# A change to a kernel

A Trainium2 kernel in raw Bass for eight cores. Each change is traced through the code before it is run; then its result is given, and at the end why.

## The inputs

The reference program's inputs, by name, type and shape, before any split over the cores:

~~~text
L0_attn_x: float32 [16, 256, 256]
L0_attn_Wq: float32 [256, 2048]
L0_attn_bq: float32 [2048]
L0_attn_Wk: float32 [256, 128]
L0_attn_bk: float32 [128]
L0_attn_Wv: float32 [256, 128]
L0_attn_bv: float32 [128]
L0_attn_Wo: float32 [2048, 256]
L0_attn_bo: float32 [256]
L0_ffn_SU_ug: float32 [256]
L0_ffn_SU_dp: float32 [1024]
L0_ffn_Wscale_ug: float32 [2048]
L0_ffn_Wscale_dp: float32 [256]
L0_ffn_W_up: float32 [1024, 256]
L0_ffn_W_gate: float32 [1024, 256]
L0_ffn_W_down: float32 [256, 1024]
L1_attn_Wqkv: float32 [256, 768]
L1_attn_Wo: float32 [256, 256]
L1_ffn_W_up: float32 [1024, 256]
L1_ffn_W_gate: float32 [1024, 256]
L1_ffn_W_down: float32 [256, 1024]
L2_attn_Wc: float32 [256, 64]
L2_attn_bc: float32 [64]
L2_attn_Wcq: float32 [64, 256]
L2_attn_bcq: float32 [256]
L2_attn_Wqr: float32 [64, 128]
L2_attn_bqr: float32 [128]
L2_attn_Wckv: float32 [256, 64]
L2_attn_bckv: float32 [64]
L2_attn_Wck: float32 [64, 256]
L2_attn_bck: float32 [256]
L2_attn_Wkr: float32 [256, 128]
L2_attn_bkr: float32 [128]
L2_attn_Wv: float32 [64, 256]
L2_attn_bv: float32 [256]
L2_attn_Wo: float32 [256, 256]
L2_attn_bo: float32 [256]
L2_ffn_w1: float32 [704, 256]
L2_ffn_w2: float32 [704, 256]
L2_ffn_w3: float32 [256, 704]
L3_attn_wq: float32 [256, 256]
L3_attn_wk: float32 [64, 256]
L3_attn_wv: float32 [64, 256]
L3_attn_wo: float32 [256, 256]
L3_ffn_lut: float32 [16]
L3_ffn_gate_idx: int32 [688, 256]
L3_ffn_up_idx: int32 [688, 256]
L3_ffn_down_idx: int32 [256, 688]
~~~

## The kernel

This version passes the check below. Parts that the changes do not touch are left out, as marked.

~~~python
from contextlib import ExitStack
from dataclasses import dataclass, field
from typing import Callable
import numpy as np
import concourse.bass as bass
import concourse.mybir as mybir
from concourse.alu_op_type import AluOpType as ALU
F32 = mybir.dt.float32
F32R = mybir.dt.float32r
BF16 = mybir.dt.bfloat16
I32 = mybir.dt.int32
U8 = mybir.dt.uint8
ACT = mybir.ActivationFunctionType
AX = mybir.AxisListType
P = 128
# ... lines 16 to 19 left out
DIM = 256
# ... lines 21 to 48 left out
    def sb(self, name, shape, dt=F32):
        if self.room is not None:
            return self.room.take(*shape[1:], dt=dt, name=name)
        return self.ctx.enter_context(self.nc.sbuf_tensor(f"{self.name}_{name}", shape, dt))
    def sem(self, name):
        self.sems.append(self.pool.take(f"{self.name}_{name}"))
        return self.sems[-1]
class Region:
    def __init__(self, ap):
        self.ap, self.taken = ap, 0
    def take(self, *shape, dt=F32):
        size = int(np.prod(shape))
        view = self.ap[:, self.taken:self.taken + size]
        self.taken += size
        assert self.taken <= self.ap.shape[1], (self.taken, self.ap.shape)
# ... lines 64 to 68 left out
        return view.rearrange(f"p ({' '.join(axes)}) -> p {' '.join(axes)}", **dict(zip(axes, shape)))
# ... lines 70 to 90 left out
def bring(order, stage, steps, behind):
    taken = [(stage, step, k) for step, k in steps]
    for step in taken:
        order.remove(step)
    at = order.index(behind) + 1
    order[at:at] = taken
def perform(nc, stages, order):
    def play(steps):
        for stage, step, k in order:
            if step in steps[stage]:
                steps[stage][step](k)
# ... lines 102 to 136 left out
class SplitWeights(Preparation):
    def __init__(self, nc, m, name, pieces, plain=(), ring=2, after=None, raw=None, within=None, start=0):
        self.nc, self.pieces, self.plain, self.RING, self.after, self.within, self.start = nc, pieces, plain, ring, after, within, start
        widest = max(int(np.prod(source.shape[1:])) for source, _, _ in pieces)
        self.raw = m.sb(f"{name}_raw", [P, self.RING, widest]) if raw is None else raw
        self.loaded = [m.sem(f"{name}_loaded{i}") for i in range(self.RING)]
        self.plain_loaded = m.sem(f"{name}_plain_loaded")
        self.hi_done, self.lo_done = m.sem(f"{name}_hi_done"), m.sem(f"{name}_lo_done")
    def raw_of(self, i):
        chunks, outputs = self.pieces[i][0].shape[1:]
        return self.raw[:, i % self.RING, 0:chunks * outputs].rearrange("p (a b) -> p a b", b=outputs)
    def load(self, sp, i):
        if i >= self.RING:
            sp.wait_ge(self.lo_done, i + 1 - self.RING)
        sp.dma_start(self.raw_of(i), self.pieces[i][0]).then_inc(self.loaded[i % self.RING], 16)
# ... lines 152 to 157 left out
    def round_hi(self, act, i):
        if i == 0 and self.after is not None:
            self.after(act)
        act.wait_ge(self.loaded[i % self.RING], 16 * (i // self.RING + 1))
# ... lines 162 to 187 left out
class OpeningWeights(SplitWeights):
    def __init__(self, nc, m, name, pieces, raws, transfers, biases):
        self.nc, self.pieces, self.raws, self.transfers, self.plain, self.after = nc, pieces, raws, transfers, [biases], None
        self.loaded = [m.sem(f"{name}_loaded{n}") for n in range(len(transfers))]
        self.transfer_of = {piece: n for n, (_, _, of) in enumerate(transfers) for piece in of}
# ... lines 193 to 196 left out
    def load(self, eng, n):
        target, source, _ = self.transfers[n]
        eng.dma_start(target, source).then_inc(self.loaded[n], 16)
    def round_hi(self, act, i):
        act.wait_ge(self.loaded[self.transfer_of[i]], 16)
        self.nc.scalar.copy(self.pieces[i][1], self.raw_of(i)).then_inc(self.hi_done, 1)
class AbsoluteSums(Preparation):
    RING = 3
    def __init__(self, m, name, matrices, raw, sums, after):
        self.halves, self.raw, self.sums, self.after = [], raw, sums, after
# ... lines 207 to 209 left out
        self.loaded = [m.sem(f"{name}_loaded{i}") for i in range(self.RING)]
# ... lines 211 to 214 left out
        eng.wait_ge(self.summed, len(self.halves))
    def load(self, sp):
        self.after(sp)
        for k, source in enumerate(self.halves):
            if k >= self.RING:
                sp.wait_ge(self.summed, k + 1 - self.RING)
            sp.dma_start(self.raw_of(k), source).then_inc(self.loaded[k % self.RING], 16)
    def vector(self, dve, slot, slots):
        first, within = 5, 18
        for k in share(slot - first, within, len(self.halves)) if first <= slot < first + within else ():
            dve.wait_ge(self.loaded[k % self.RING], 16 * (k // self.RING + 1))
            dve.tensor_reduce(self.sums[:, k:k + 1], self.raw_of(k), AX.X, ALU.add,
                              apply_absolute_value=True).then_inc(self.summed, 1)
class TernaryScales(Preparation):
    def __init__(self, m, name, counts, sums, sums_ready, scales, halves, total):
        self.counts, self.sums, self.sums_ready, self.scales, self.halves, self.total = counts, sums, sums_ready, scales, halves, total
        self.ones = m.sb(f"{name}_ones", [P, P])
        self.both = m.sb(f"{name}_both", [P, len(counts)])
        self.set_up, self.totalled, self.added = m.sem(f"{name}_set_up"), m.sem(f"{name}_totalled"), m.sem(f"{name}_added")
        self.scaled, self.halved = m.sem(f"{name}_scaled"), m.sem(f"{name}_halved")
    def tensor(self, pe, slot, slots):
        if slot == 1:
            self.sums_ready(pe)
            pe.wait_ge(self.set_up, 1)
            pe.matmul(self.total, self.ones[:], self.sums, start=True, stop=True).then_inc(self.totalled, 1)
    def vector(self, dve, slot, slots):
        if slot == 0:
            dve.memset(self.ones[:], 1.0).then_inc(self.set_up, 1)
        if slot == 2:
            dve.wait_ge(self.totalled, 1)
            by_matrix = self.total.rearrange("p (k two) -> p k two", two=2)
            dve.tensor_reduce(self.both[:], by_matrix, AX.X, ALU.add).then_inc(self.added, 1)
            dve.wait_ge(self.added, 1)
            for k, count in enumerate(self.counts):
                dve.tensor_scalar(self.scales[:, k:k + 1], self.both[:, k:k + 1], 1.0 / count, QUANT_EPS,
                                  ALU.mult, ALU.add).then_inc(self.scaled, 1)
            dve.wait_ge(self.scaled, len(self.counts))
            for sign, factor in enumerate((0.5, -0.5)):
                dve.tensor_scalar(self.halves[:, sign], self.scales, factor, None, ALU.mult).then_inc(self.halved, 1)
        if slot == slots - 1:
            dve.wait_ge(self.halved, 2)
class TernaryWeights(Preparation):
    RING = 2
    def __init__(self, m, name, matrices, raw, below, after):
        self.matrices, self.raw, self.below, self.after = matrices, raw, below, after
        self.loaded = [m.sem(f"{name}_loaded{i}") for i in range(self.RING)]
        self.compared, self.done = m.sem(f"{name}_compared"), m.sem(f"{name}_done")
        self.count = 2 * len(matrices)
    def columns(self, i):
        size = int(np.prod(self.matrices[i // 2][0].shape[1:])) // 2
        return size, slice(i % 2 * size, (i % 2 + 1) * size)
    def sync(self, sp, slot, slots):
        if slot == 0:
            self.after(sp)
        for i in share(slot, slots, self.count):
            size, columns = self.columns(i)
            if i >= self.RING:
                sp.wait_ge(self.done, i + 1 - self.RING)
            sp.dma_start(self.raw[:, i % self.RING, 0:size], flat(self.matrices[i // 2][0])[:, columns]).then_inc(
                self.loaded[i % self.RING], 16)
    def vector(self, dve, slot, slots):
        for i in share(slot, slots, self.count):
            _, ternary, half, minus_half = self.matrices[i // 2]
            size, columns = self.columns(i)
            raw, below = self.raw[:, i % self.RING, 0:size], self.below[:, i % self.RING, 0:size]
            dve.wait_ge(self.loaded[i % self.RING], 16 * (i // self.RING + 1))
            if i >= self.RING:
                dve.wait_ge(self.done, i + 1 - self.RING)
            dve.tensor_scalar(below, raw, minus_half, None, ALU.is_lt).then_inc(self.compared, 1)
            dve.wait_ge(self.compared, i + 1)
            dve.scalar_tensor_tensor(out=ternary[:, columns], in0=raw, scalar=half, in1=below, op0=ALU.is_gt,
                                     op1=ALU.subtract).then_inc(self.done, 1)
        if slot == slots - 1:
# ... lines 288 to 321 stand in the diff
        self.until = 0
    def begin(self, fraction):
        at, self.until = self.until, round(fraction * self.count)
# ... lines 325 to 357 stand in the diff
                       (self.xb, self.xa, 2), (x0, self.xb, 3))[k]
        if k in (2, 5, 6):
            dve.wait_ge(self.merged, 7 * c + k)
# ... lines 361 to 392 stand in the diff
                pool.wait_ge(self.lut_loaded, 16)
# ... lines 394 to 404 stand in the diff
                pool.dma_start(self.chunks[c - 2][1], self.x0[c % 2]).then_inc(self.stored[c % 2], 16)
    def wait_stored(self, eng, chunks):
        for parity, stored in enumerate(self.stored):
            eng.wait_ge(stored, 16 * len(range(parity, chunks, 2)))
class LookUpSpan(Preparation):
    def __init__(self, look_up, at, until):
        self.look_up, self.at, self.until = look_up, at, until
    def due(self, slot, slots):
        return [divmod(self.at + n, 8) for n in share(slot, early(slots), self.until - self.at)] if slot < early(slots) else []
    def scalar(self, act, slot, slots):
        self.look_up.scalar(act, self.due(slot, slots))
    def vector(self, dve, slot, slots):
        self.look_up.vector(dve, self.due(slot, slots))
    def gpsimd(self, pool, slot, slots):
        self.look_up.gpsimd(pool, self.due(slot, slots))
class Beside:
    def __init__(self, *preparations):
        self.preparations = preparations
    def sync(self, sp, slot, slots):
        for p in self.preparations:
            p.sync(sp, slot, slots)
    def tensor(self, pe, slot, slots):
        for p in self.preparations:
            p.tensor(pe, slot, slots)
    def scalar(self, act, slot, slots):
        for p in self.preparations:
            p.scalar(act, slot, slots)
    def vector(self, dve, slot, slots):
        for p in self.preparations:
            p.vector(dve, slot, slots)
    def gpsimd(self, pool, slot, slots):
        for p in self.preparations:
            p.gpsimd(pool, slot, slots)
class Norm:
    def __init__(self, m, consts, x_all):
        self.z = m.sb("z", [P, 2, TILES, DIM])
        self.stats = m.sb("stats", [P, 2, TILES, 6])
        self.mean_var = m.sb("mean_var", [P, 2, TILES, 2])
        self.rstd = m.sb("rstd", [P, 2, TILES, 1])
        self.minus_half = consts["minus_half"]
        self.eps = consts["eps"]
        self.z_ready, self.var_eps_ready = m.sem("z_ready"), m.sem("var_eps_ready")
        self.measured = m.sem("measured")
        self.rstd_ready, self.y_ready = m.sem("rstd_ready"), m.sem("y_ready")
        self.x_all = x_all
    def add_and_measure(self, dve, n, sublayer_out, x_res, factor=None):
        par = n % 2
        wait(dve, self.y_ready, TILES, n, -TILES)
        if factor is None:
            dve.tensor_tensor(self.z[:, par], sublayer_out, x_res, ALU.add).then_inc(self.z_ready, 1)
        else:
            dve.scalar_tensor_tensor(out=self.z[:, par], in0=sublayer_out, scalar=factor, in1=x_res,
                                     op0=ALU.mult, op1=ALU.add).then_inc(self.z_ready, 1)
        dve.wait_ge(self.z_ready, n + 1)
        for t in range(TILES):
            dve.bn_stats(self.stats[:, par, t], self.z[:, par, t]).then_inc(self.measured, 1)
        dve.wait_ge(self.measured, 3 * TILES * n + TILES)
        for t in range(TILES):
            dve.bn_aggr(self.mean_var[:, par, t], self.stats[:, par, t]).then_inc(self.measured, 2)
    def invert_root(self, pool, n):
        par = n % 2
        pool.wait_ge(self.measured, 3 * TILES * (n + 1))
        rstd = self.rstd[:, par, :, 0]
        wait(pool, self.y_ready, TILES, n, -TILES)
        pool.tensor_tensor(rstd, self.mean_var[:, par, :, 1], self.eps, ALU.add).then_inc(self.var_eps_ready, 1)
        pool.wait_ge(self.var_eps_ready, n + 1)
        pool.tensor_tensor(rstd, rstd, self.minus_half, ALU.pow).then_inc(self.rstd_ready, 1)
    def normalise(self, dve, n):
        par = n % 2
        dve.wait_ge(self.rstd_ready, n + 1)
        for t in range(TILES):
            dve.tensor_scalar(self.x_all[:, n % SEQS, t], self.z[:, par, t], self.mean_var[:, par, t, 0:1], self.rstd[:, par, t],
# ... lines 477 to 479 left out
    def store(self, sp, n, target, stored):
        self.wait_y(sp, n)
        sp.dma_start(target, self.x_all[:, n % SEQS]).then_inc(stored, 16)
# ... lines 483 to 500 left out
def of_chunk(scale, m):
    return scale[:, m:m + 1] if scale.shape[1] > 1 else scale[:]
H_RING = 3
def ffn_stage(nc, m_, i, turned, norm, bank, handed_over, hidden, w, act_func, act_scale=None, mul_scale=None, down_scale=None,
              x_to=None, stored=None, beside=Beside(), hidden_ready=None, down_ready=None):
# ... lines 506 to 538 left out
    def sync(sp):
        def besides(n):
            beside.sync(sp, n, SLOTS)
        def store(b):
            if x_to is not None:
                norm.store(sp, first + b, x_to(b), stored)
                if b == SEQS - 1:
                    sp.wait_ge(stored, 16 * SEQS)
        return {"beside": besides, "normalise": store}
    def tensor(pe):
# ... lines 549 to 552 left out
        def hidden_sides(n):
# ... lines 554 to 561 left out
            for side, weights in enumerate((w["act"], w["mul"])):
# ... lines 563 to 585 left out
    def scalar(act):
        def x_split(b):
            turned.to_hi(act, nc, first - SEQS + b, bank(X_BANKS[b]))
        def activate(n):
            act.wait_ge(sides_ready, n + 1)
            wait(act, h32_ready, 1, n, -1)
            nc.scalar.activation(acted[:, n % 2], pH(n)[:, 0], act_func,
                                 scale=1.0 if act_scale is None else of_chunk(act_scale, n % M)).then_inc(acted_ready, 1)
# ... lines 594 to 600 left out
    def vector(dve):
        def x_split(b):
            turned.to_lo(dve, first - SEQS + b, bank(X_BANKS[b]))
        def multiply(n):
# ... lines 605 to 607 left out
            if mul_scale is None:
                step = dve.tensor_tensor(h32[:, n % 2], side, acted[:, n % 2], ALU.mult)
            else:
                step = dve.scalar_tensor_tensor(out=h32[:, n % 2], in0=side, scalar=of_chunk(mul_scale, n % M),
# ... lines 612 to 635 left out
class FoldSources:
    FACTORS = ("signs_in", "signs_hidden", "act_scale", "mul_scale", "down_scale")
    def __init__(self, m, arrays, prefix, raw_region, factors, H):
        self.raw, taken = {}, 0
        self.shape = {n: arrays[f"{prefix}_{n}"].shape[1:] for n in FFN_MATRICES}
        for n, shape in self.shape.items():
            size = int(np.prod(shape))
            self.raw[n] = raw_region[:, taken:taken + size]
            taken += size
# ... lines 645 to 647 left out
        self.factor = {n: self.factors[:, int(end - count):int(end)] for n, count, end in zip(self.FACTORS, counts, ends)}
        self.loaded = {n: m.sem(f"{prefix}_{n}_loaded") for n in FFN_MATRICES + ("factors", "H")}
        self.transfers = [("factors", self.factors[:], arrays[f"{prefix}_factors"]), ("H", self.H[:], arrays["hadamard"])]
        self.transfers += [(n, self.raw[n], flat(arrays[f"{prefix}_{n}"])) for n in FFN_MATRICES]
    def load(self, sp):
        for n, target, source in self.transfers:
            sp.dma_start(target, source).then_inc(self.loaded[n], 16)
    def wait(self, eng, n):
        eng.wait_ge(self.loaded[n], 16)
def fold_stage(nc, m_, sources, w, ring, ring_free):
# ... lines 658 to 662 left out
    folded, folded_hi, folded_lo = m_.sem("folded"), m_.sem("folded_hi"), m_.sem("folded_lo")
    signs = {"act": sources.factor["signs_in"], "mul": sources.factor["signs_in"], "down": sources.factor["signs_hidden"]}
    steps = []
    for n in ("down", "act", "mul"):
        chunks, outputs = sources.shape[n]
        for i in range(chunks):
            for first in range(0, outputs, 512):
                steps.append((n, i, first, min(512, outputs - first)))
    begins = {n: [s for s, step in enumerate(steps) if step[0] == n][0] for n in FFN_MATRICES}
    PAIRINGS = ("down1", "down2", "down4", "act", "mul")
    schedule = [("scale", "factors"), ("scale", "down")] + [("cross", n) for n in PAIRINGS] + [("fold", s) for s in range(len(steps))]
    def cross(eng, target, source, n, distance):
        pairs = dict(two=2, r=distance * sources.shape[n][1])
        to, of = target.rearrange("p (g two r) -> p g two r", **pairs), source.rearrange("p (g two r) -> p g two r", **pairs)
        eng.tensor_tensor(to[:, :, 0], of[:, :, 0], of[:, :, 1], ALU.add).then_inc(paired, 1)
        eng.tensor_tensor(to[:, :, 1], of[:, :, 0], of[:, :, 1], ALU.subtract).then_inc(paired, 1)
    def tensor(pe):
        def fold(s):
            n, i, first, count = steps[s]
            if s == 0:
                sources.wait(pe, "H")
            if s < RING:
                pe.wait_ge(*ring_free)
            else:
                pe.wait_ge(folded_lo, s + 1 - RING)
            if s == begins[n]:
                pe.wait_ge(paired, 2 * (PAIRINGS.index("down4" if n == "down" else n) + 1))
            at = i * sources.shape[n][1] + first
            pe.matmul(ring[s % RING][:, 0:count], sources.H[:], crossed[n][:, at:at + count], start=True, stop=True).then_inc(folded, 1)
        return {"fold": fold}
    def scalar(act):
        def fold(s):
            n, i, first, count = steps[s]
            if s == 0:
                act.wait_ge(factors_scaled, 3)
            act.wait_ge(folded, s + 1)
            nc.scalar.activation(w[n][:, HI, i, first:first + count], ring[s % RING][:, 0:count], ACT.Identity,
                                 scale=signs[n][:, i:i + 1]).then_inc(folded_hi, 1)
        return {"fold": fold}
    def vector(dve):
        def scale(what):
# ... lines 704 to 713 left out
            chunks, outputs = sources.shape["down"]
            by_output = dict(a=chunks, b=outputs)
            dve.tensor_tensor(one.rearrange("p (a b) -> p a b", **by_output), sources.raw["down"].rearrange("p (a b) -> p a b", **by_output),
                              sources.factor["down_scale"].unsqueeze(1).to_broadcast([P, chunks, outputs]), ALU.mult).then_inc(down_scaled, 1)
        def fold(s):
            n, i, first, count = steps[s]
            dve.wait_ge(folded_hi, s + 1)
            dve.scalar_tensor_tensor(out=w[n][:, LO, i, first:first + count], in0=ring[s % RING][:, 0:count],
                                     scalar=signs[n][:, i:i + 1], in1=f32(w[n][:, HI, i, first:first + count]),
                                     op0=ALU.mult, op1=ALU.subtract).then_inc(folded_lo, 1)
        return {"scale": scale, "fold": fold}
    def gpsimd(pool):
        def pairing(n):
# ... lines 727 to 739 left out
            else:
                sources.wait(pool, "mul")
                pool.wait_ge(folded, begins["act"])
# ... lines 743 to 745 left out
    return stage, (folded_lo, len(steps))
QUAD = 32
PROB_PAIRS = 4
def heads_stage(nc, m_, i, turned_x, norm, bank, handed_over, consts, heads, kv_heads, dims, scale, w, split, rope, rooms, causal=False, beside=Beside()):
    SLOT = P // (4 if 3 * dims + 1 <= QUAD else 2)
# ... lines 751 to 817 left out
    turn_count = {turn: n + 1 for n, turn in enumerate(turns)}
# ... lines 819 to 854 left out
    set_up, first_tile_read = m_.sem("set_up"), m_.sem("first_tile_read")
# ... lines 856 to 870 left out
        waits = left.get(number)
# ... lines 872 to 876 left out
    for step, k in schedule:
        if step == "turn":
            number, waits = place(step, k, turn_count[k] - 1)
            bank_of[k], waits_of[k] = bank(number), waits
            left[number] = [(turn_copied, turn_count[k])] + ([(k_copied, k_order.index(k) + 1)] if k[0] == "k" else [])
# ... lines 882 to 901 left out
    def tensor(pe):
# ... lines 903 to 935 left out
        def turn(k):
            which, s, i = k
            for taken in waits_of[k]:
                pe.wait_ge(*taken)
# ... lines 940 to 943 left out
            if turn_count[k] == 1:
                pe.wait_ge(set_up, 3)
# ... lines 946 to 951 left out
        def add_mask(to, mask):
            return pe.matmul(to, consts["ident_bf16"], mask.unsqueeze(1).to_broadcast([P, 2, P]), start=False, stop=True,
                             skip_group_check=True)
        def scores(p):
# ... lines 956 to 962 left out
            if p < 2:
                for taken in (0, 1, 2) if causal else (2 * p, 2 * p + 1):
                    if taken in handed_over:
                        pe.wait_ge(*handed_over[taken])
            if p >= 2:
                pe.wait_ge(max_ready, p - 1)
            for t, (_, start, end) in reversed(list(enumerate(spans))):
# ... lines 970 to 976 left out
        def scoresT(p):
# ... lines 978 to 992 left out
            else:
                for t, (at, start, end) in enumerate(spans_T):
                    for n, (b, j) in enumerate(pair):
# ... lines 996 to 1002 left out
        def values(n):
# ... lines 1004 to 1011 left out
            for t, (at, start, end) in enumerate(spans_T):
                for g, (b, j) in enumerate(four):
# ... lines 1014 to 1018 left out
        def unstack(n):
            for taken in waits_of[n]:
                pe.wait_ge(*taken)
# ... lines 1022 to 1048 left out
    def scalar(act):
        def x_split(s):
            turned_x.to_hi(act, nc, first_n - SEQS + s, X_BANKS[s])
        def values_in(s):
            if s == 0:
                act.wait_ge(set_up, 3)
# ... lines 1055 to 1065 left out
        def turn(k):
# ... lines 1067 to 1071 left out
            if turn_count[k] == 1:
                act.wait_ge(set_up, 4)
# ... lines 1074 to 1078 left out
        def exponentials(p):
# ... lines 1080 to 1082 left out
            nc.scalar.activation(probs[:, p % PROB_PAIRS], home_T(p)[:, :, 0:WIDTH], ACT.Exp, scale=scale).then_inc(probs_ready, 1)
# ... lines 1084 to 1098 left out
    def vector(dve):
# ... lines 1100 to 1117 left out
        def turn(k):
# ... lines 1119 to 1122 left out
            if turn_count[k] == 1:
                dve.wait_ge(set_up, 4)
# ... lines 1125 to 1137 left out
        def maxima(p):
            s, b, first = of_pair(p)
            if p == 0:
                dve.wait_ge(set_up, 3)
            dve.wait_ge(scores_ready, p + 1)
            column = b * P + first * SLOT + GUARD
            to = f32(q_pad)[:, s, :, column:column + SLOT + 1:SLOT]
            if causal:
                for t in range(TILES):
                    dve.tensor_reduce(to[:, t], of_tile(p, t), AX.X, ALU.max, negate=True).then_inc((first_tile_read, max_ready)[t], 1)
            else:
                dve.tensor_reduce(to, pS[p % 2][:].rearrange("p t (j q) -> p t j q", j=2), AX.X, ALU.max,
                                  negate=True).then_inc(max_ready, 1)
        def divide(n):
# ... lines 1152 to 1156 left out
            to = o[:, s].rearrange("p t (a h d) -> p a t h d", h=4, d=dims)[:, first // 4:first // 4 + 2]
            for half in range(2):
                last = dve.tensor_tensor(to[:, half], quads[:, 2 * half:2 * half + 2, :, 0:dims],
# ... lines 1160 to 1173 left out
    def gpsimd(pool):
        def set_pads(_):
            norm.wait_y(pool, first_n - SEQS)
            split.all_split(pool)
            pool.memset(f32(k_pad).rearrange("p s t (h e) -> p (s t h) e", e=SLOT)[:, :, GUARD:SLOT], 1.0).then_inc(set_up, 1)
            pool.memset(f32(q_pad).rearrange("p s t (h e) -> p (s t h) e", e=SLOT)[:, :, GUARD:SLOT], 0.0).then_inc(set_up, 1)
            pool.memset(v.rearrange("p s t h e -> p (s t h) e")[:, :, dims:QUAD], 1.0).then_inc(set_up, 1)
        def clear_others(_):
            pool.wait_ge(*handed_over[3])
            pool.memset(f32(kT).rearrange("p r b j q -> p (r b j q)"), 0.0).then_inc(set_up, 1)
# ... lines 1184 to 1196 left out
SCORE_RING = 3
REDUCED = 4
def token_stage(nc, m_, i, turned_x, norm, bank, handed_over, consts, heads, nope, rope, scale, w, split, kept, shared, big, beside=Beside()):
# ... lines 1200 to 1208 left out
    schedule = [("set_up", 0), ("turn_x", 0), ("x_split", 0), ("latents", 0), ("bias_residual", 0), ("project", 0), ("rotate", 0),
# ... lines 1210 to 1238 left out
    set_up, bias_hi, bias_lo, res_biased = m_.sem("set_up"), m_.sem("bias_hi"), m_.sem("bias_lo"), m_.sem("res_biased")
# ... lines 1240 to 1253 left out
    def tensor(pe):
# ... lines 1255 to 1269 left out
        def project(n):
# ... lines 1271 to 1273 left out
            if n == 0:
                pe.wait_ge(set_up, 1)
# ... lines 1276 to 1344 left out
    def scalar(act):
# ... lines 1346 to 1350 left out
        def latents(s):
            act.wait_ge(lat_ready, s + 1)
            nc.scalar.activation(lat[:, HI, s], pX[s][:, 0:TOK], ACT.Identity, bias=kept["latent_bias"]).then_inc(lat_hi, 1)
# ... lines 1354 to 1358 left out
        def exponentials(n):
# ... lines 1360 to 1362 left out
            nc.scalar.activation(probs[:, n % 2], shifted[:, n % 2], ACT.Exp, scale=scale).then_inc(probs_ready, 1)
# ... lines 1364 to 1366 left out
        return {"set_up": set_biases, "x_split": x_split, "latents": latents, "project": copy_q, "exp": exponentials, "gather": values_hi}
    def vector(dve):
# ... lines 1369 to 1387 left out
        def products(n, k):
# ... lines 1389 to 1395 left out
            to = score_prod[:, (2 * n + k) % SCORE_RING].rearrange("p d (i j) -> p d i j", i=heads)
            dve.tensor_tensor(to, k_plain[:, dims].unsqueeze(2).to_broadcast([P, CHUNK, heads, heads]),
# ... lines 1398 to 1420 left out
        def weighted(n, k):
# ... lines 1422 to 1427 left out
            to = value_prod[:, k].rearrange("p j (i d) -> p j i d", i=heads)
            dve.tensor_tensor(to, v[:, others].unsqueeze(2).to_broadcast([P, CHUNK, heads, nope]),
# ... lines 1430 to 1453 left out
    def gpsimd(pool):
# ... lines 1455 to 1465 left out
        def rope_products(n):
# ... lines 1467 to 1470 left out
            for half in range(2):
                dims = slice(CHUNK // 2 * half, CHUNK // 2 * (half + 1))
                to = prod_rope[:, n % 2, dims].rearrange("p d (i j) -> p d i j", i=heads)
                pool.tensor_tensor(to, q[:, dims].unsqueeze(3).to_broadcast([P, CHUNK // 2, heads, heads]),
# ... lines 1475 to 1478 left out
        def set_rows(_):
            split.all_plain(pool)
            pool.memset(f32(ones_rows[:]), 1.0).then_inc(set_up, 1)
            pool.wait_ge(set_up, 1)
# ... lines 1483 to 1495 left out
        return {"set_up": set_rows, "rotate": turn_rotated, "bias_residual": bias_residual, "measure": measure, "prepare": prepare}
# ... lines 1497 to 1502 left out
class Sequence:
# ... lines 1504 to 1506 left out
    def ordinal(self, key, b):
# ... lines 1508 to 1510 left out
        if isinstance(body, int):
            before = sum(len(present(at)) for at in range(-1, body))
            return before + present(body).index(key) + 1
        before = len(present(-1)) + len(present(0)) + (body - 1) * len(self.keys)
        return before + [k for k, _ in self.keys].index(key) + 1
def wide_stage(nc, m_, i, norm, bank, consts, x_loaded, heads, scale, w, bias, split, rooms, beside=Beside(), load_ahead=()):
# ... lines 1517 to 1545 left out
    def split_at(slot):
        return [piece for piece, at in enumerate(SPLIT_SLOTS) if at == slot]
# ... lines 1548 to 1550 left out
    for b in range(-1, SEQS + 2):
        for at, (step, h) in enumerate(schedule):
# ... lines 1553 to 1574 left out
    set_up, v_cleared, res_biased = m_.sem("set_up"), m_.sem("v_cleared"), m_.sem("res_biased")
# ... lines 1576 to 1590 left out
    def tensor(pe):
# ... lines 1592 to 1704 left out
        def start(_):
            pe.wait_ge(set_up, 2)
            consts["loaded"](pe)
        return {"start": start, "turn_x": turn_x, "k": k_, "v": v_, "q": q_, "scores": scores, "scoresT": scoresT, "values": values,
                "turn_out": turn_out, "out": out, "turn_max": turn_max}
    def scalar(act):
# ... lines 1711 to 1722 left out
        def k_hi(k):
# ... lines 1724 to 1728 left out
            nc.scalar.activation(kT[:, par, HI], bank_q_of(("k", 0), b)[:, 0], ACT.Identity, bias=bias["k"]).then_inc(projected_hi, 1)
        def q_hi(k):
# ... lines 1731 to 1734 left out
            nc.scalar.activation(qT[:, HI, h], bank_q_of(("q", h), b)[:, 0], ACT.Identity, bias=bias["q"][:, h:h + 1]).then_inc(projected_hi, 1)
        def exponentials(k):
# ... lines 1737 to 1740 left out
            nc.scalar.activation(probs[:, h % WIDE_PROBS], pST[h % 2], ACT.Exp, scale=scale).then_inc(probs_ready, 1)
# ... lines 1742 to 1747 left out
    def vector(dve):
# ... lines 1749 to 1766 left out
        def k_lo(k):
# ... lines 1768 to 1772 left out
            dve.scalar_tensor_tensor(out=kT[:, par, LO], in0=bank_q_of(("k", 0), b)[:, 0], scalar=bias["k"], in1=f32(kT[:, par, HI]),
                                     op0=ALU.add, op1=ALU.subtract).then_inc(emptied_q, 1)
        def q_lo(k):
# ... lines 1776 to 1778 left out
            dve.scalar_tensor_tensor(out=qT[:, LO, h], in0=bank_q_of(("q", h), b)[:, 0], scalar=bias["q"][:, h:h + 1],
                                     in1=f32(qT[:, HI, h]), op0=ALU.add, op1=ALU.subtract).then_inc(emptied_q, 1)
        def v_biased(k):
# ... lines 1782 to 1784 left out
            for t in range(TILES):
                last = dve.tensor_tensor(v[:, par, t, 0:WD], bank_q_of(("v", 0), b)[:, t, 0:WD], bias["v"], ALU.add)
# ... lines 1787 to 1819 left out
        def start(_):
            dve.memset(v[:], 0.0).then_inc(v_cleared, 1)
            dve.memset(neg_max[:], 0.0).then_inc(set_up, 1)
            dve.wait_ge(v_cleared, 1)
            dve.memset(v[:, :, :, WD:WD + 1], 1.0).then_inc(set_up, 1)
            dve.wait_ge(set_up, 2)
# ... lines 1826 to 1832 left out
    def gpsimd(pool):
        def add_bias(k):
            b, h = k
            par = b % 2
            if h == 1:
                pool.wait_ge(turned, bank_t.ordinal(("turn_x", 0), b))
                for t in range(TILES):
                    last = pool.tensor_tensor(norm.x_all[:, b, t], norm.x_all[:, b, t], bias["out"], ALU.add)
# ... lines 1841 to 1870 left out
def into_tokens(order, ffn, count, tokens, recycle):
    bring(order, recycle, [("cleared", 0)], (ffn, "down", count - 4))
    bring(order, tokens, [("set_up", 0), ("turn_x", 0)], (recycle, "cleared", 0))
# ... lines 1874 to 1876 left out
def recycle_stage(semaphores, passed, recycled):
# ... lines 1878 to 1882 left out
    def gpsimd(pool):
        def clear(_):
            for sem, value in passed:
                pool.wait_ge(sem, value)
# ... lines 1887 to 1895 left out
def constants_stage(m, c, arrays, x_all, x_loaded, lut_loaded, masks, split):
    ident_loaded, masks_loaded, filled, cast = m.sem("ident_loaded"), m.sem("masks_loaded"), m.sem("filled"), m.sem("cast")
    c["loaded"] = lambda eng: eng.wait_ge(ident_loaded, 16)
# ... lines 1899 to 1902 left out
    def sync(sp):
        def load(_):
# ... lines 1905 to 1910 left out
            sp.dma_start(c["lut"], arrays["f3_lut"]).then_inc(lut_loaded, 16)
# ... lines 1912 to 1918 left out
    def vector(dve):
# ... lines 1920 to 1922 left out
        def cast_masks(_):
            dve.tensor_copy(c["ident_bf16"], c["ident"]).then_inc(cast, 1)
            dve.wait_ge(masks_loaded, 16)
            for i, n in enumerate(("mask_qk", "mask_kq")):
# ... lines 1927 to 1936 left out
def build(nc, arrays, output, looked_up):
# ... lines 1938 to 1950 left out
    with ExitStack() as ctx:
# ... lines 1952 to 1958 left out
        lut = LookedUpWeights(m, "lut", consts["lut"], lut_loaded, [
            (flat(arrays[f"f3_{n}"])[:, first:first + LookedUpWeights.CHUNK], flat(looked_up[n])[:, first:first + LookedUpWeights.CHUNK])
            for n in looked_up for first in range(0, int(np.prod(looked_up[n].shape[1:])), LookedUpWeights.CHUNK)])
# ... lines 1962 to 1977 left out
        def ternary(mem, layer, first, raw, below, after):
            w = carve(room(OF_FFN, 6144), f"f{layer}", FFN_MATRICES, 1)
            matrices = [(arrays[f"f{layer}_{n}"], flat(w[n][:, 0]), halves[:, 0, first + k:first + k + 1],
                         halves[:, 1, first + k:first + k + 1]) for k, n in enumerate(FFN_MATRICES)]
# ... lines 1982 to 1993 left out
        bias = {n: biases[:, int(end - size):int(end)] for n, end, size in zip(("k", "q", "v", "out"), ends, (1, heads, P, DIM))}
# ... lines 1995 to 2024 left out
        a0, ring_free = wide_stage(nc, mem, 0, norm, bank, consts, x_loaded, heads, float(1 / np.sqrt(np.float32(P))), w, bias, split, rooms,
# ... lines 2026 to 2028 left out
        fold_mem = Memory(nc, ctx, "fold", room(A0_RAW, 4096, "fold_"), pool)
        fold, f0_folded = fold_stage(nc, fold_mem, f0_sources, f0_w, [bank(4), bank(5)], ring_free)
# ... lines 2031 to 2058 left out
        order = in_order(start, a0, fold, f0, a1, f1)
        for what, behind in (("down1", 1), ("down2", 3), ("down4", 5), ("act", 7)):
            bring(order, fold, [("cross", what)], (a0, "values", (1, behind)))
        bring(order, fold, [("scale", "factors"), ("scale", "down")], (a0, "values", (1, 0)))
        for n in range(8):
            bring(order, fold, [("fold", 2 * n)], (a0, "scoresT", (1, 8 + n)))
            bring(order, fold, [("fold", 2 * n + 1)], (a0, "values", (1, 7 + n)))
        bring(order, fold, [("cross", "mul")], (fold, "fold", 7))
# ... lines 2067 to 2075 left out
        f2_w, f2_ternary = ternary(a2_mem, 2, 3, lut.buffers[:, 2:6].rearrange("p (r a) b -> p r (a b)", r=2),
                                   lut.buffers[:, 6:8].bitcast(BF16), lambda eng: lut.wait_stored(eng, len(lut.chunks)))
# ... lines 2078 to 2103 left out
        f3 = ffn_stage(nc, f3_mem, 7, turned, norm, bank, a3.leaves, FFN_HIDDEN[3], f3, ACT.Silu, x_to=x_to, stored=output_stored,
# ... lines 2105 to 2110 left out
        bring(order, f2, [("hidden", 0), ("beside", 0)], (a2, "other_weighted", 3))
        bring(order, f2, [("hidden", 1), ("halves", 0), ("beside", 1)], (a2, "gather", 1))
        bring(order, f2, [("hidden", 2), ("halves", 1), ("down", 0), ("beside", 2)], (a2, "measure", 1))
        into_heads(order, f2, 12, a3)
        from_heads(order, a3, f3, ("values", 15), ("values", 15), ("divide", 7))
        perform(nc, (start, a0, fold, f0, a1, f1, recycle, a2, f2, a3, f3), order)
def chunked(w):
    w = np.pad(w, ((0, -w.shape[0] % P), (0, 0)))
    return np.ascontiguousarray(w.reshape(-1, P, w.shape[1]).transpose(1, 0, 2))
def by_chunk(vector):
    return np.ascontiguousarray(vector.reshape(-1, P).T)
def on_every_partition(vector):
    return np.ascontiguousarray(np.broadcast_to(vector, (P, vector.shape[0])))
def widened(w, columns):
    return np.pad(w, ((0, 0), (0, columns - w.shape[1])))
def rope_table(heads, dims, pair_of, negative):
    frequencies = (np.float32(1) / np.float32(10000) ** (np.arange(0, dims, 2, dtype=np.float32) / np.float32(dims))).astype(np.float32)
    angle = (np.arange(TOK, dtype=np.float32)[None] * frequencies[:, None]).astype(np.float32).astype(np.float64)
    dim = np.repeat(np.arange(dims), heads)
    cos, sin = np.cos(angle)[pair_of[dim]], np.sin(angle)[pair_of[dim]] * np.where(negative[dim], -1, 1)[:, None]
    table = np.stack([cos, sin], 1).astype(np.float32)
    return np.pad(table, ((0, P - len(table)), (0, 0), (0, 0)))
def rope_by_token(dims, pair_of, negative):
    table = rope_table(1, dims, pair_of, negative)[0:dims]
    return np.ascontiguousarray(table.reshape(dims, 2, TILES, P).transpose(3, 2, 1, 0).reshape(P, 2 * TILES, dims))
def layout(i):
    a = {"x": i["L0_attn_x"].reshape(-1, TILES, P, DIM).transpose(0, 2, 1, 3)}
    row, col = np.arange(P)[:, None], np.arange(P)[None]
    a["ident"] = (row == col).astype(np.float32)
    a["masks"] = np.stack([np.where(col > row, MASKED, 0), np.where(row > col, MASKED, 0)], 1).astype(np.float32)
    bits = np.arange(P)[:, None] & np.arange(P)
    parity = sum((bits >> k) & 1 for k in range(7)) % 2
    a["hadamard"] = (1 - 2 * parity).astype(np.float32)
    a["a0_q"] = chunked(i["L0_attn_Wq"]).reshape(P, DC, -1, QUARTET * P).transpose(0, 2, 1, 3)
    a["a0_out"] = chunked(i["L0_attn_Wo"])
    a["a0_kv"] = np.concatenate([w.reshape(P, -1) for w in (chunked(i["L0_attn_Wk"]), chunked(widened(i["L0_attn_Wv"], 2 * P)))], 1)
    a["a0_biases"] = np.concatenate([by_chunk(i["L0_attn_bk"]), by_chunk(i["L0_attn_bq"]), on_every_partition(i["L0_attn_bv"]),
                                     on_every_partition(i["L0_attn_bo"])], 1)
    a["f0_act"], a["f0_mul"], a["f0_down"] = chunked(i["L0_ffn_W_gate"].T), chunked(i["L0_ffn_W_up"].T), chunked(i["L0_ffn_W_down"].T)
    hidden = FFN_HIDDEN[0]
    a["f0_factors"] = np.concatenate([by_chunk(i["L0_ffn_SU_ug"]), by_chunk(i["L0_ffn_SU_dp"]), by_chunk(i["L0_ffn_Wscale_ug"][hidden:]),
                                      by_chunk(i["L0_ffn_Wscale_ug"][:hidden]), on_every_partition(i["L0_ffn_Wscale_dp"])], 1)
    dims = 16
    halves = (np.arange(dims) % (dims // 2), np.arange(dims) < dims // 2)
    order = (np.arange(DIM // dims)[:, None] * dims + np.concatenate([np.arange(0, dims, 2), np.arange(1, dims, 2)])).ravel()
    a["a1_sides"] = chunked(np.concatenate([i["L1_attn_Wqkv"][:, :DIM][:, order], i["L1_attn_Wqkv"][:, DIM:2 * DIM][:, order]], 1))
    a["a1_v"], a["a1_out"] = chunked(i["L1_attn_Wqkv"][:, 2 * DIM:]), chunked(i["L1_attn_Wo"])
    a["a1_rope"] = rope_by_token(dims, *halves)
    a["f1_act"], a["f1_mul"], a["f1_down"] = chunked(i["L1_ffn_W_up"].T), chunked(i["L1_ffn_W_gate"].T), chunked(i["L1_ffn_W_down"].T)
    rope_dims = 8
    half = rope_dims // 2
    a["a2_latent"] = chunked(np.concatenate([i["L2_attn_Wc"], i["L2_attn_Wckv"]], 1))
    a["a2_latent_bias"] = by_chunk(np.concatenate([i["L2_attn_bc"], i["L2_attn_bckv"]]))
    of_q = np.concatenate([i["L2_attn_Wcq"], i["L2_attn_Wqr"]], 1)
    of_kv = np.concatenate([i["L2_attn_Wck"], i["L2_attn_Wv"]], 1)
    tok = np.zeros((P, of_q.shape[1] + of_kv.shape[1]), np.float32)
    tok[0:P // 2, 0:of_q.shape[1]], tok[P // 2:P, of_q.shape[1]:] = of_q, of_kv
    a["a2_tok"], a["a2_kr"] = chunked(tok), chunked(i["L2_attn_Wkr"])
    tok_bias = np.concatenate([i["L2_attn_bcq"], i["L2_attn_bqr"], i["L2_attn_bkr"], i["L2_attn_bck"], i["L2_attn_bv"]])
    a["a2_tok_bias"] = np.zeros((P, 2 * TOK), np.float32)
    for row in range(0, P, QUAD):
        a["a2_tok_bias"][row] = tok_bias[2 * TOK * (row // (P // 2)):][0:2 * TOK]
    a["a2_out"], a["a2_out_bias"] = chunked(i["L2_attn_Wo"]), on_every_partition(i["L2_attn_bo"])
    halves = (np.arange(rope_dims) % half, np.arange(rope_dims) < half)
    a["a2_rope"] = rope_by_token(rope_dims, *halves)
    a["f2_act"], a["f2_mul"] = (chunked(widened(i[f"L2_ffn_{n}"].T, PADDED[2])) for n in ("w1", "w2"))
    a["f2_down"] = chunked(i["L2_ffn_w3"].T)
    slot = np.arange(32)
    head = 4 * (4 * (slot // 16) + slot % 4) + slot // 4 % 4
    order = (head[:, None] * rope_dims + np.arange(rope_dims)).ravel()
    a["a3_sides"] = chunked(np.concatenate([i["L3_attn_wq"].T[:, order], i["L3_attn_wk"].T], 1))
    place = np.arange(32)
# ... lines 2183 to 2189 stand in the diff
    a["f3_down"] = chunked(np.pad(i["L3_ffn_down_idx"].T, ((0, pad), (0, 0)), constant_values=0))
    return {n: np.ascontiguousarray(v) for n, v in a.items()}
def kernel(**inputs):
    import concourse.bacc as bacc
    from concourse.bass_utils import run_bass_kernel_spmd
    arrays = layout({n: np.asarray(v) for n, v in inputs.items()})
    nc = bacc.Bacc("TRN2", target_bir_lowering=False, num_devices=CORES)
    drams = {n: nc.dram_tensor(f"in_{n}", (SEQS,) + v.shape[1:] if n == "x" else v.shape, I32 if v.dtype.kind == "i" else F32, kind="ExternalInput").ap()
             for n, v in arrays.items()}
    output = nc.dram_tensor("out", (SEQS, TOK, DIM), F32, kind="ExternalOutput").ap()
    looked_up = {n: nc.dram_tensor(f"looked_up_{n}", arrays[f"f3_{n}"].shape, F32, kind="Internal").ap() for n in FFN_MATRICES}
    build(nc, drams, output, looked_up)
    shared = {f"in_{n}": v for n, v in arrays.items() if n != "x"}
    own_x = arrays["x"].reshape(CORES, SEQS, P, TILES, DIM)
    result = run_bass_kernel_spmd(nc, [{"in_x": own_x[core], **shared} for core in range(CORES)], core_ids=list(range(CORES)))
    return np.concatenate([result.results[core]["out"] for core in range(CORES)], 0)
~~~

## The check

Each version is built for the chip and then run in the instruction-level simulator with its race detector on. The run must end, and the outputs must be finite and agree with the reference within bounds. A version can fail by a data race, a semaphore race, a deadlock, NaN or inf, wrong values, a read of memory that it has not written, or a refusal by the build. The simulator fills memory that was never written with NaN and refuses most reads of bytes that still belong to an earlier tile. The race detector takes semaphore waits and drains, with what follows from them, as order. Queue order serves between TensorE's matmuls and transposes, except in the row-tile case below; on another engine it does not order a compute instruction's write after an earlier compute instruction's read, whatever the distance. It also counts as data races, when nothing orders them, two engines on one PSUM bank and 32-partition quadrant, reads included; two matmuls from different row tiles of one tiling mode into one bank and quadrant; and two Pool instructions in which different Q7 cores both read or both write the same 16 partitions, the cores being counted from each operand's start partition. A wait on an engine's compute instruction covers its earlier compute instructions. Most reads of SBUF or PSUM bytes last written under another tensor's name are refused, padding included.

## Change 1, to the kernel above

~~~diff
--- before.py
+++ after.py
@@ -288,34 +288,22 @@
             dve.wait_ge(self.done, self.count)
 class LookedUpWeights:
     CHUNK, LEAVES, MERGES, LAG = 384, 8, 7, 2
-    FOLDS = (-7.5, -4.0, -2.0)
-    THRESHOLDS = (8.0, 4.0, 2.0, 1.0)
+    BITS = (8, 4, 2, 1)
+    TAKEN_AT = (2, 4, 6, 7)
     MERGES_AFTER = {1: (0,), 3: (1, 2), 5: (3,), 7: (4, 5, 6)}
-    @staticmethod
-    def order():
-        entries = []
-        for leaf in range(16):
-            bits = [leaf >> k & 1 for k in range(4)]
-            value = bits[0] + 0.5
-            for fold, bit in zip((2.0, 4.0, 7.5), bits[1:]):
-                value = fold + value if bit else fold - value
-            entries.append(int(value))
-        return entries
     def __init__(self, m, name, lut, lut_loaded, chunks):
         self.lut, self.lut_loaded, self.chunks = lut, lut_loaded, chunks
         C = self.CHUNK
         self.buffers = m.sb(f"{name}_buffers", [P, 8, C])
-        self.index = self.buffers[:, 0].bitcast(I32)
-        self.folded = [self.buffers[:, 1, 0:C // 2].bitcast(BF16), self.buffers[:, 1, C // 2:].bitcast(BF16), m.sb(f"{name}_folded", [P, C], BF16)[:]]
+        self.index = [self.buffers[:, n].bitcast(I32) for n in range(2)]
+        self.value = [self.buffers[:, n].bitcast(U8).rearrange("p (c byte) -> p c byte", byte=4)[:, :, 0] for n in range(2)]
         self.x0 = [self.buffers[:, 2], self.buffers[:, 3]]
         self.xa, self.xb = self.buffers[:, 4], self.buffers[:, 5]
         self.y = [self.buffers[:, 6], self.buffers[:, 7]]
-        self.low_bit = m.sb(f"{name}_low_bit", [P, 2, C], BF16)
-        self.bit = m.sb(f"{name}_bit", [P, 2, 3, C], U8)
+        self.bit = m.sb(f"{name}_bit", [P, 2, 4, C], U8)
         self.steps = m.sb(f"{name}_steps", [P, self.LEAVES])
-        self.fold_bias = m.sb(f"{name}_fold_bias", [P, 3])
         self.set_up, self.loaded, self.stored = m.sem(f"{name}_set_up"), m.sem(f"{name}_loaded"), [m.sem(f"{name}_stored{i}") for i in range(2)]
-        self.fold_ready, self.compared = m.sem(f"{name}_fold_ready"), m.sem(f"{name}_compared")
+        self.taken = m.sem(f"{name}_taken")
         self.leaf_ready, self.merged = m.sem(f"{name}_leaf_ready"), m.sem(f"{name}_merged")
         self.nc = m.nc
         self.count = 8 * (len(chunks) + 1) + 4
@@ -325,33 +313,22 @@
         return LookUpSpan(self, at, self.until)
     def leaf(self, c, v):
         return (self.x0[c % 2], self.y[0], self.xa, self.y[1], self.xb, self.y[0], self.xa, self.y[1])[v]
-    def fold(self, act, c, k):
-        if k == 0:
-            if c == 0:
-                act.wait_ge(self.set_up, 4)
-            act.wait_ge(self.loaded, 16 * (c + 1))
-        else:
-            act.wait_ge(self.fold_ready, 3 * c + k)
-        if c > 0:
-            act.wait_ge(self.compared, 4 * (c - 1) + k + 2)
-        of = self.index if k == 0 else self.folded[k - 1]
-        self.nc.scalar.activation(self.folded[k], of, ACT.Abs, bias=self.fold_bias[:, k:k + 1]).then_inc(self.fold_ready, 1)
     def write_leaf(self, act, c, v):
         if v == 0:
-            act.wait_ge(self.compared, 4 * (c + 1))
+            if c == 0:
+                act.wait_ge(self.set_up, 1)
+            act.wait_ge(self.taken, 4 * (c + 1))
             if c >= 2:
                 act.wait_ge(self.stored[c % 2], 16 * (c // 2))
         free = {1: 7 * (c - 1) + 4, 2: 7 * (c - 1) + 6, 3: 7 * (c - 1) + 5, 4: 7 * c, 5: 7 * c + 1, 6: 7 * c + 3, 7: 7 * c + 2}.get(v, 0)
         if free > 0:
             act.wait_ge(self.merged, free)
-        self.nc.scalar.activation(self.leaf(c, v), self.low_bit[:, c % 2], ACT.Identity, scale=self.steps[:, v:v + 1],
+        self.nc.scalar.activation(self.leaf(c, v), self.bit[:, c % 2, 3], ACT.Identity, scale=self.steps[:, v:v + 1],
                                   bias=self.lut[:, 2 * v:2 * v + 1]).then_inc(self.leaf_ready, 1)
     def scalar(self, act, due):
         for c, v in due:
             if 0 <= c - 1 < len(self.chunks):
                 self.write_leaf(act, c - 1, v)
-            if c < len(self.chunks) and v in (0, 2, 4):
-                self.fold(act, c, v // 2)
     def merge(self, dve, c, k):
         x0, y = self.x0[c % 2], self.y
         to, of, bit = ((x0, y[0], 1), (self.xa, y[1], 1), (x0, self.xa, 2), (self.xb, y[0], 1), (self.xa, y[1], 1),
@@ -361,32 +338,29 @@
         else:
             dve.wait_ge(self.leaf_ready, 8 * c + {0: 2, 1: 4, 3: 6, 4: 8}[k])
         if k == 0:
-            dve.wait_ge(self.compared, 4 * (c + 1))
+            dve.wait_ge(self.taken, 4 * (c + 1))
         dve.copy_predicated(to, self.bit[:, c % 2, 3 - bit], of).then_inc(self.merged, 1)
     def vector(self, dve, due):
         for c, v in due:
+            if c < len(self.chunks) and v in self.TAKEN_AT:
+                self.take_bit(dve, c, self.TAKEN_AT.index(v))
             c, v = divmod(8 * c + v - self.LAG, 8)
             if 0 <= c - 1 < len(self.chunks):
                 for k in self.MERGES_AFTER.get(v, ()):
                     self.merge(dve, c - 1, k)
-    def compare(self, pool, c, k):
+    def take_bit(self, dve, c, k):
         if k == 0:
-            pool.wait_ge(self.loaded, 16 * (c + 1))
+            dve.wait_ge(self.loaded, 16 * (c + 1))
             if c >= 2:
-                pool.wait_ge(self.merged, 7 * (c - 1))
-        else:
-            pool.wait_ge(self.fold_ready, 3 * c + k)
+                dve.wait_ge(self.merged, 7 * (c - 1))
         if k == 3 and c >= 2:
-            pool.wait_ge(self.leaf_ready, 8 * (c - 1))
-        of = self.index if k == 0 else self.folded[k - 1]
-        to = self.low_bit[:, c % 2] if k == 3 else self.bit[:, c % 2, k]
-        pool.tensor_scalar(to, of, self.THRESHOLDS[k], None, ALU.is_ge).then_inc(self.compared, 1)
+            dve.wait_ge(self.leaf_ready, 8 * (c - 1))
+        dve.tensor_scalar(self.bit[:, c % 2, k], self.value[c % 2], self.BITS[k], None, ALU.bitwise_and).then_inc(self.taken, 1)
     def load(self, pool, c):
         if c < len(self.chunks):
-            if c > 0:
-                pool.wait_ge(self.fold_ready, 3 * (c - 1) + 1)
-                pool.wait_ge(self.compared, 4 * (c - 1) + 1)
-            pool.dma_start(self.index, self.chunks[c][0]).then_inc(self.loaded, 16)
+            if c >= 2:
+                pool.wait_ge(self.taken, 4 * (c - 1))
+            pool.dma_start(self.index[c % 2], self.chunks[c][0]).then_inc(self.loaded, 16)
     def gpsimd(self, pool, due):
         for c, v in due:
             if c == 0 and v == 0:
@@ -394,11 +368,7 @@
                 self.load(pool, 0)
                 pairs = self.lut.rearrange("p (v two) -> p v two", two=2)
                 pool.tensor_tensor(self.steps[:], pairs[:, :, 1], pairs[:, :, 0], ALU.subtract).then_inc(self.set_up, 1)
-                for k, fold in enumerate(self.FOLDS):
-                    pool.memset(self.fold_bias[:, k:k + 1], fold).then_inc(self.set_up, 1)
-            if c < len(self.chunks) and v in (0, 1, 3, 5):
-                self.compare(pool, c, (0, 1, 3, 5).index(v))
-            if c < len(self.chunks) and v == 6:
+            if c < len(self.chunks) and v == 1:
                 self.load(pool, c + 1)
             if v == 3 and 0 <= c - 2 < len(self.chunks):
                 pool.wait_ge(self.merged, 7 * (c - 1))
@@ -2183,7 +2153,7 @@
     of_out = order.reshape(32, rope_dims)[4 * (2 * (place // 8) + place % 2) + place % 8 // 2].ravel()
     a["a3_v"], a["a3_out"] = chunked(i["L3_attn_wv"].T), chunked(i["L3_attn_wo"].T[of_out])
     a["a3_rope"] = rope_by_token(rope_dims, *halves)
-    a["f3_lut"] = on_every_partition(i["L3_ffn_lut"][LookedUpWeights.order()])
+    a["f3_lut"] = on_every_partition(i["L3_ffn_lut"])
     pad = PADDED[3] - FFN_HIDDEN[3]
     for n, name in (("act", "gate_idx"), ("mul", "up_idx")):
         a[f"f3_{n}"] = chunked(np.pad(i[f"L3_ffn_{name}"].T, ((0, 0), (0, pad)), constant_values=0))
~~~

### Trace

**Step 1. Hunks in order.**
- Class constants: `FOLDS`, `THRESHOLDS` and `order()` go; `BITS = (8, 4, 2, 1)` and `TAKEN_AT = (2, 4, 6, 7)` come.
- `__init__`: `index` becomes two I32 views, of buffers 0 and 1. `value` is a U8 view of byte 0 of each word. `folded`, `low_bit` and `fold_bias` go. `bit` grows to `[P, 2, 4, C]`. Semaphore `taken` replaces `fold_ready` and `compared`.
- ACT: `fold` is removed; `write_leaf` waits for `set_up` 1 and `taken`, and reads `bit[:, c % 2, 3]`.
- DVE: `merge` k=0 waits for `taken`; `take_bit` is issued by DVE at v = 2, 4, 6, 7.
- Pool: `compare` and the bias memsets are removed; `load(c + 1)` moves from v = 6 to v = 1, with new waits.
- `layout`: `f3_lut` is in natural order.

**Step 2. Space and views.** Per partition, `bit` grows from 2·3·384 = 2304 to 3072 bytes. Gone are `low_bit` (1536), the separate `folded` (768) and `fold_bias` (12). Space shrinks. Each `value[n]` is 384 elements at a step of 4 bytes inside a 1536-byte row. Byte 0 is the low byte, and the indices run 0 to 15, so it holds the whole index. The DMA target `self.index[c % 2]` is I32, as the source is.

**Step 3. Is the bit operation legal, and right?** `dve.tensor_scalar(self.bit[:, c % 2, k], self.value[c % 2], self.BITS[k], None, ALU.bitwise_and)` reads and writes U8 in SBUF. The Trainium skill's page on DVE scalar operands says that AND is exact in raw-bit mode and that an immediate there is a raw 32-bit pattern. The integer 8 must therefore reach the chip as pattern 8, and `BITS` holds Python ints, not floats. The builder's encoding is not printed, so a small risk stays. The results are 0 or 8, 0 or 4, 0 or 2, and 0 or 1. The first three serve only as predicates, where nonzero must count as true. The last is multiplied by `steps`, and 0 or 1 is what that needs.

**Step 4. Does the tree select the right entry?** Leaf v is lut[2v] + bit0·(lut[2v+1] − lut[2v]). Merge k=0 puts y[0] (leaf 1) over x0 (leaf 0) by plane 3−1 = 2, mask 2. k=2 uses plane 1, mask 4. k=6 uses plane 0, mask 8, with xb holding leaves 4 to 7. Index 13 = 1101b takes leaf 6's odd entry, which is lut[13]. Natural order is right, and the changed `f3_lut` matches it.

**Step 5. `set_up`.** Pool waits for `lut_loaded` 16, then issues the `steps` subtraction, which adds 1. ACT waits for `set_up` 1 at c=0, v=0. This covers both `steps` and the bias columns of `lut`. The three removed increments went with the old wait for 4.

**Step 6. Are the bit planes overwritten early?** Chunk 2, k=0 waits for `merged` 7, all merges of chunk 0. With LAG 2 the last of them (lagged v=7) is issued at raw (2,1), before `take_bit(2, 0)` at (2,2). So the wait can be met and it covers planes 0 to 2. Plane 3 is read by ACT: k=3 waits for `leaf_ready` 8, chunk 0's eight leaves, which ACT issues over due slots (1,0) to (1,7). For a middle chunk 5 the values are 28 and 32, again every reader of chunk 3. That closes the reuse.

**Step 7. Are the bits ready for their readers?** ACT leaf 0 of chunk c waits for `taken` 4(c+1), four increments per chunk. Chunk 0 needs 4, issued by DVE by (0,7); ACT asks at (1,0). Merge k=0 of chunk 0 comes at raw (1,3), after `take_bit(1, 0)` at (1,2). The wait for 4 is met by chunk 0's own takes, since one engine gives all increments and its queue is strict FIFO. No cycle appears: the last chunk's merges follow in the remaining due entries.

**Step 8. Is an index buffer overwritten while read?** `load(c)` for c ≥ 2 waits for `taken` 4(c−1). Load 2 goes into index[0] and waits for 4: chunk 0's four takes are done. Load 3 goes into index[1] and waits for 8. The data order against earlier readers holds. Buffer 1 no longer has `folded` in it. The ternary stage's printed carve-outs are buffers 2:6 and 6:8, so they do not touch either index buffer.

**Step 9. Does `loaded` still tell which load landed?** The old load waited for `fold_ready` 3(c−1)+1 and `compared` 4(c−1)+1, both of which follow a wait for `loaded` 16c. So one load at a time was in flight. Now, first trips on Pool:
- (0,0): wait for `lut_loaded`, `load(0)` adds 16 to `loaded`, subtraction.
- (0,1): `self.load(pool, c + 1)` with argument 1. The guard `if c >= 2` is false, so no wait is made and `load(1)` adds 16 to the same `loaded`.

Between the two Pool waits for nothing that follows load 0's completion. DVE then runs `dve.wait_ge(self.loaded, 16 * (c + 1))` with c=0, that is, 16. Both loads may be in flight, and both feed the one semaphore.

The Trainium skill's DMA page says that sixteen engines post their increments independently, that two in-flight DMAs sharing one semaphore can meet a wait before the first has landed, and that a shared queue does not order completion. So the increments of load 1 can meet the wait meant for load 0.

**Step 10. Middle and last trips.** Load 3 at (2,1) waits for `taken` 8, which shows that chunk 1 was taken. Load 2 (issued at (1,1) after `taken` 4) may still be in flight. `take_bit(2, 0)` waits for 48; after loads 0 and 1 the count is 32, and the next 16 may come from load 2 or load 3. The gate on `taken` trails by two chunks, so the overlap recurs up to the last pair. Only the final chunk's wait needs the full total. By contrast `stored` is split by parity, and `SplitWeights` uses `loaded[i % self.RING]`; here the buffers were doubled and the semaphore was not.

**Step 11. Does something else order load 1 after load 0?** Pool's only wait before load 1 in these printed lines is for the LUT load, and other preparations' Pool steps need not follow `loaded`. The wait on `merged` at v=3 begins with c−2 ≥ 0. Nothing printed closes the gap.

**Step 12. Weighing.** The bit arithmetic, lookup order, reuse waits and space hold on the printed lines. The fault is the single `loaded` with two DMAs outstanding, met at the very first `take_bit`. It has a data-race side too, the DVE read of index[0] against load 0's write, but the ambiguous wait is its cause and the more direct finding. The immediate's encoding is a lesser risk. The forecast is a semaphore race on `lut_loaded`'s neighbour, the class's own `loaded` semaphore, at the wait for 16.

Verdict before the run: it fails with a semaphore race (chance of passing: 9 in 100).

### Result

The version failed with a semaphore race.

~~~text
SemaphoreRace: DVE (I-5456) waits for semaphore $105 all_lut_loaded >= 16, which can be met by Pool (I-7109) (incremented it to 16) and also by Pool (I-7111) (incremented it to 32): on hardware the wait may pass after either.
~~~

## Trying a fix

Step 9 found this: the DVE wait for `all_lut_loaded >= 16` is chunk 0's in `take_bit`; the Pool increments to 16 and 32 are `load(0)` and `load(1)`. Each index buffer needs its own semaphore, counted per parity, so that both loads may stay in flight.

~~~diff
--- before.py
+++ after.py
@@ -303,5 +303,6 @@
         self.bit = m.sb(f"{name}_bit", [P, 2, 4, C], U8)
         self.steps = m.sb(f"{name}_steps", [P, self.LEAVES])
-        self.set_up, self.loaded, self.stored = m.sem(f"{name}_set_up"), m.sem(f"{name}_loaded"), [m.sem(f"{name}_stored{i}") for i in range(2)]
+        self.set_up = m.sem(f"{name}_set_up")
+        self.loaded, self.stored = ([m.sem(f"{name}_{what}{i}") for i in range(2)] for what in ("loaded", "stored"))
         self.taken = m.sem(f"{name}_taken")
         self.leaf_ready, self.merged = m.sem(f"{name}_leaf_ready"), m.sem(f"{name}_merged")
@@ -351,5 +352,5 @@
     def take_bit(self, dve, c, k):
         if k == 0:
-            dve.wait_ge(self.loaded, 16 * (c + 1))
+            dve.wait_ge(self.loaded[c % 2], 16 * (c // 2 + 1))
             if c >= 2:
                 dve.wait_ge(self.merged, 7 * (c - 1))
@@ -361,5 +362,5 @@
             if c >= 2:
                 pool.wait_ge(self.taken, 4 * (c - 1))
-            pool.dma_start(self.index[c % 2], self.chunks[c][0]).then_inc(self.loaded, 16)
+            pool.dma_start(self.index[c % 2], self.chunks[c][0]).then_inc(self.loaded[c % 2], 16)
     def gpsimd(self, pool, due):
         for c, v in due:
~~~

Loads 0 and 1 now count apart. Load c reuses a semaphore only after `taken` 4(c−1), which follows the DVE wait for load c−2, so no later increment can meet that wait. The class holds eight semaphores, as before the change. The index buffers and leaf waits stay as traced. The remaining risk is a fault that the race hid, such as the encoding of the integer AND immediate, and it looks small. Chance of passing: 85 in 100.

The patched version passed the check.

The run confirms that one semaphore per index buffer removes the race and that none of the checked faults lay behind it; the patched version was not run on a chip. The patch cures the fault without added waits: loads 0 and 1 may still be in flight together, and nothing of the change is given up. The doubt in the forecast about the AND immediate is settled for the simulator. The printed code shows no other place to mend.

## Why change 1 failed

The rule rests on the Trainium skill's DMA page: where a wait counts only some of the DMAs in flight on one semaphore, the increments of another can meet it, since the same queue gives no completion order. A wait for the total of all of them would be safe, and so is an increment ordered after the wait or after the increments that the wait counted. The earlier kernel was safe with one, because load c first waited for `fold_ready` and `compared` of chunk c−1, and both follow `loaded` 16c.

A chip could be harmed too: DVE could read bytes of `index[0]` that load 0 has not yet written (not run).

The trace in hindsight. The forecast of a semaphore race was right, and steps 9 and 10 decided it and hold. Step 11 looked only at printed lines, since other Pool work is partly left out; the message confirms that nothing orders the pair. Step 12's data-race side is part of the same fault, and the patched version does not have it. The doubts in step 3 on the immediate's encoding and on nonzero predicates are settled for the simulator by the patched version, which passed with those lines unchanged; for the chip that pass settles nothing.

To carry over. When a load buffer is doubled and the next DMA is issued earlier, check whether two DMAs can now be in flight on one completion semaphore. If a wait there counts only some of them and nothing orders the others' increments after it or after the counted ones, give each slot its own semaphore, and check that reuse of a slot is gated by a reader that waited for its previous load.
